# A change to a kernel

A Trainium2 kernel in Tile for eight cores. Each change is traced through the code before it is run; then its result is given, and at the end why.

## The inputs

From the reference program:

~~~python
kernel_name = 'mk_prb_d1_jaxref_r4_046dae'
~~~

The reference program's inputs, by name, type and shape, before any split over the cores:

~~~text
L0_attn_hidden_states: bfloat16 [2, 1024, 1024]
L0_attn_Wqkv: bfloat16 [3072, 1024]
L0_attn_q_ln_w: bfloat16 [1024]
L0_attn_q_ln_b: bfloat16 [1024]
L0_attn_k_ln_w: bfloat16 [1024]
L0_attn_k_ln_b: bfloat16 [1024]
L0_attn_Wout: bfloat16 [1024, 1024]
L0_ffn_weight_real: bfloat16 [1024, 1024]
L0_ffn_bias: bfloat16 [1024]
~~~

## The kernel

This version passes the check below.

~~~python
import numpy as np
import ml_dtypes
from concourse import act_sets, bass, mybir
BF = mybir.dt.bfloat16
F32 = mybir.dt.float32
AF = mybir.ActivationFunctionType
OP = mybir.AluOpType
AX = mybir.AxisListType
LN_EXP_SET = next(i for i, a in enumerate(act_sets.SETS) if a.name == "natural_log_exp_and_others")
P = 128
S = 1024
D = 1024
NB = 8
NCH = 4
HPC = 8
DT = 8
ISQ = 32.0 ** -0.5
EPS = 1e-5
MASK = -30000.0
GROUP8 = [list(range(8))]
def input_shard_spec():
    four = ("core_b", "hbm")
    return {
        "L0_attn_hidden_states": ("core_a", None, None),
        "L0_attn_Wout": (four, None),
        "L0_ffn_weight_real": (four, None),
        "L0_ffn_bias": (four,),
        "L0_attn_q_ln_w": (four,),
        "L0_attn_q_ln_b": (four,),
        "L0_attn_k_ln_w": (four,),
        "L0_attn_k_ln_b": (four,),
    }
def _split3(a):
    bf = ml_dtypes.bfloat16
    a = a.astype(np.float32)
    hi = a.astype(bf)
    r = a - hi.astype(np.float32)
    mid = r.astype(bf)
    lo = (r - mid.astype(np.float32)).astype(bf)
    return np.stack([hi, mid, lo], -1)
def _alibi_table():
    slopes = 2.0 ** (-(np.arange(1, 33, dtype=np.float32) * np.float32(0.25)))
    pos = np.arange(S, dtype=np.float32)
    t = np.zeros((8, P, NB, HPC, 3), ml_dtypes.bfloat16)
    for core in range(8):
        for h in range(HPC):
            t[core, :, :, h, :] = (
                _split3(np.float32(slopes[(core % 4) * HPC + h] / ISQ) * pos).reshape(NB, P, 3).transpose(1, 0, 2)
            )
    return t.reshape(8, P, NB * HPC * 3)
def _spread(tc, out, in_, stream):
    with tc.collective(replica_groups=GROUP8, shared_outs=[out], sems=1, stream=stream) as cc:
        (recv,) = cc.sems
        inc = cc.remote_dma_broadcast_einops(out, in_, remote_sem=recv, repeat="R p f -> S p R f")
        cc.wait_inc(recv, inc, acquire=[out])
def kernel(tc, ins, outs):
    nc = tc.nc
    out = outs[0]
    x = ins["L0_attn_hidden_states"]
    wqkv = ins["L0_attn_Wqkv"]
    pid = nc.sync.partition_id()
    grp = pid % 4
    pid_v = nc.vector.partition_id()
    base_v = (pid_v // 4) * 4
    col_v = (pid_v % 4) * 256
    pid_t = nc.tensor.partition_id()
    base_t = (pid_t // 4) * 4
    table = nc.inline_tensor(_alibi_table(), name="alibi_table")
    tri_d = nc.inline_tensor(
        np.tile(np.tril(np.full((P, P), MASK, np.float32), -1), (1, 2)).astype(ml_dtypes.bfloat16), name="tri_const"
    )
    ident_d = nc.inline_tensor(np.eye(P, dtype=ml_dtypes.bfloat16), name="ident_const")
    from contextlib import ExitStack
    with ExitStack() as st:
        con = st.enter_context(tc.sbuf_pool(name="con", bufs=1))
        wk = st.enter_context(tc.sbuf_pool(name="wk", bufs=2))
        w2 = st.enter_context(tc.sbuf_pool(name="w2", bufs=2))
        w4 = st.enter_context(tc.sbuf_pool(name="w4", bufs=4))
        pp = st.enter_context(tc.sbuf_pool(name="pp", bufs=8))
        psS = st.enter_context(tc.psum_pool(name="psS", bufs=2))
        psM = st.enter_context(tc.psum_pool(name="psM", bufs=2))
        psT = st.enter_context(tc.psum_pool(name="psT", bufs=1))
        psO = st.enter_context(tc.psum_pool(name="psO", bufs=1))
        ident = con.tile([P, P], BF, name="ident")
        xs = con.tile([P, NB, D], BF, name="xs")
        wraw = con.tile([P, 10, D], BF, name="wraw")
        xv = x[0].rearrange("(n p) d -> p n d", p=P)
        wf = ins["L0_ffn_weight_real"]
        wo = ins["L0_attn_Wout"]
        lnb = con.tile([P, 2, 512], BF, name="lnb")
        pad = con.tile([P, NB, 2, HPC, 64], BF, name="pad")
        tab = con.tile([P, NB, HPC, 3], BF, name="tab")
        tri = con.tile([P, 2 * P], BF, name="tri")
        bias = con.tile([1, 256], BF, name="bias")
        def load_x(i, n):
            nc.sync.dma_start(out=xs[:, i:i + n, :], in_=xv[:, i:i + n, :])
        def load_w(part):
            nc.sync.dma_start(
                out=wraw[:, 2 * part:2 * part + 2, :],
                in_=wqkv[bass.ds(grp * 256 + part * 1024, 256), :].rearrange("(j p) d -> p j d", p=P),
            )
        load_x(0, 1)
        nc.sync.dma_start(out=ident[:], in_=ident_d[:, :])
        load_x(1, 1)
        load_w(0)
        load_w(1)
        load_x(2, 2)
        nc.sync.dma_start(out=tab[:].rearrange("p a h s -> p (a h s)"),
                          in_=table[bass.ds(pid, 1), :, :].rearrange("o p f -> (o p) f"))
        nc.sync.dma_start(out=tri[:], in_=tri_d[:, :])
        load_w(2)
        for t, nm in enumerate(("q_ln_w", "k_ln_w", "q_ln_b", "k_ln_b")):
            nc.sync.dma_start(
                out=lnb[:, t // 2, (t % 2) * 256:(t % 2) * 256 + 256],
                in_=ins["L0_attn_" + nm][:].unsqueeze(0).broadcast_to([P, 256]),
            )
        load_x(4, 2)
        load_x(6, 2)
        nc.sync.dma_start(out=wraw[:, 6:8, :], in_=wf.rearrange("(j p) d -> p j d", p=P))
        nc.sync.dma_start(out=wraw[:, 8:10, :], in_=wo.rearrange("(j p) d -> p j d", p=P))
        nc.sync.dma_start(out=bias[:], in_=ins["L0_ffn_bias"][:].unsqueeze(0))
        ones1 = con.tile([1, P], BF, name="ones1")
        nc.gpsimd.memset(ones1[:], 1.0)
        nc.gpsimd.memset(pad[:, :, :, :, 32:64].rearrange("p a t h d -> p (a t) h d"), 0.0)
        nc.gpsimd.memset(pad[:, :, 0, :, 32:35], 1.0)
        nc.gpsimd.memset(pad[:, :, 1, :, 35:40], 1.0)
        nc.gpsimd.tensor_copy(pad[:, :, 1, :, 32:35], tab[:])
        nc.gpsimd.tensor_scalar(pad[:, :, 0, :, 35:38], tab[:], -1.0, None, OP.mult)
        epsb = con.tile([P, 1], F32, name="epsb")
        nc.vector.memset(epsb[:], EPS)
        nc.scalar.add_instruction(
            mybir.InstLoadActFuncSet(
                name=nc.get_next_instruction_name(), engine=mybir.EngineType.Activation,
                act_func_set_id=LN_EXP_SET, ins=[], outs=[],
            )
        )
        vaug = con.tile([P, NB, HPC, 33], BF, name="vaug")
        nc.gpsimd.memset(vaug[:], 1.0)
        xnT = con.tile([P, DT, S], BF, name="xnT")
        wT = con.tile([P, DT, 10 * P], BF, name="wT")
        QT = con.tile([P, 4, S], BF, name="QT")
        KT = con.tile([P, 4, S], BF, name="KT")
        def evac(eng, dst, src):
            if eng == "a":
                nc.scalar.copy(dst, src)
            else:
                nc.vector.tensor_copy(dst, src)
        def weight(part, eng):
            src = wraw[:, 2 * part:2 * part + 2, :]
            if part == 3:
                ws = wk.tile([P, 2, D], BF, name="wsc")
                asum = wk.tile([P, 2], F32, name="asum")
                for j in range(2):
                    nc.scalar.activation(ws[:, j, :], src[:, j, :], AF.Abs, accum_out=asum[:, j:j + 1])
                al = wk.tile([P, 2], F32, name="al")
                nc.vector.tensor_scalar(al[:], asum[:], 1.0 / D, None, OP.mult)
                sg = wk.tile([P, 2, D], BF, name="wsg")
                nc.scalar.activation(sg[:], src, AF.Sign)
                ws = wk.tile([P, 2, D], BF, name="wsc")
                for j in range(2):
                    nc.vector.tensor_scalar(ws[:, j, :], sg[:, j, :], al[:, j:j + 1], None, OP.mult)
                src = ws[:]
            tp = psS.tile([P, DT, 2, P], BF, name="sp")
            for j in range(2):
                for d in range(DT):
                    nc.tensor.transpose(tp[:, d, j, :], src[:, j, d * P:(d + 1) * P], ident[:])
            evac(eng, wT[:, :, part * 256:part * 256 + 256], tp[:].rearrange("p d j c -> p d (j c)"))
        def rstd_of(var_ap, shape, name):
            lv = w4.tile(shape, F32, name=name + "l")
            nc.scalar.activation(lv[:], var_ap, AF.Ln, bias=epsb[:])
            rs = w4.tile(shape, F32, name=name + "r")
            nc.scalar.activation(rs[:], lv[:], AF.Exp, scale=-0.5)
            return rs
        def xpair(c, eng):
            tp = psS.tile([P, DT, 2, P], BF, name="sp")
            for b in range(2):
                mv = w4.tile([P, 2], F32, name="xmv")
                bn = w4.tile([P, 2, 6], F32, name="xbn")
                for h in range(2):
                    nc.vector.bn_stats(bn[:, h, :], xs[:, 2 * c + b, h * 512:(h + 1) * 512])
                nc.vector.bn_aggr(mv[:], bn[:].rearrange("p a b -> p (a b)"))
                rs = rstd_of(mv[:, 1:2], [P, 1], "x")
                xn = w4.tile([P, D], BF, name="xn")
                nc.vector.tensor_scalar(xn[:], xs[:, 2 * c + b, :], mv[:, 0:1], rs[:], OP.subtract, OP.mult)
                for d in range(DT):
                    nc.tensor.transpose(tp[:, d, b, :], xn[:, d * P:(d + 1) * P], ident[:])
            evac(eng, xnT[:, :, c * 256:c * 256 + 256], tp[:].rearrange("p d j c -> p d (j c)"))
        def proj(ps_ap, i, w0, n):
            for d in range(DT):
                nc.tensor.matmul(
                    ps_ap, lhsT=xnT[:, d, i * P:(i + 1) * P], rhs=wT[:, d, w0:w0 + n],
                    start=(d == 0), stop=(d == DT - 1),
                )
        def qk_chunk(c):
            st_s = w4.tile([P, 24], F32, name="st_s")
            raws = []
            for b in range(2):
                i = 2 * c + b
                ps = psM.tile([P, 512], F32, name="pm")
                proj(ps[:], i, 0, 512)
                raw = w4.tile([P, 512], BF, name="raw")
                nc.vector.tensor_scalar(raw[:], ps[:], 8.0, -8.0, OP.min, OP.max)
                for t in range(2):
                    o = (2 * b + t) * 6
                    nc.vector.bn_stats(st_s[:, o:o + 6], raw[:, t * 256:(t + 1) * 256])
                raws.append(raw)
            st_a = w4.tile([P, 8, 24], F32, name="st_a")
            _spread(tc, st_a[:], st_s[:], "st")
            return raws, st_a
        def qk_finish(c, raws, st_a):
            mv = wk.tile([P, 4, 2], F32, name="qmv")
            stc = wk.tile([P, 4, 4, 6], F32, name="stc")
            nc.vector.tensor_copy(stc[:], st_a[:, bass.ds(base_v, 4), :].rearrange("p r (k s) -> p k r s", s=6))
            for k in range(4):
                nc.vector.bn_aggr(mv[:, k, :], stc[:, k].rearrange("p r s -> p (r s)"))
            rs = rstd_of(mv[:, :, 1:2].rearrange("p a b -> p (a b)"), [P, 4], "q")
            for b in range(2):
                i = 2 * c + b
                nrm = wk.tile([P, 512], BF, name="nrm")
                for t in range(2):
                    k = 2 * b + t
                    nc.vector.tensor_scalar(
                        nrm[:, t * 256:(t + 1) * 256], raws[b][:, t * 256:(t + 1) * 256],
                        mv[:, k, 0:1], rs[:, k:k + 1], OP.subtract, OP.mult,
                    )
                nw = wk.tile([P, 512], BF, name="nw")
                nc.vector.tensor_tensor(nw[:], nrm[:], lnb[:, 0, :], OP.mult)
                dst = pad[:, i, :, :, 0:32]
                nc.vector.tensor_tensor(
                    dst, nw[:].rearrange("p (t h d) -> p t h d", t=2, d=32),
                    lnb[:, 1, :].rearrange("p (t h d) -> p t h d", t=2, d=32), OP.add,
                )
            transposes(c, 1, KT)
            transposes(c, 0, QT)
        def transposes(c, t, dst):
            tp = psT.tile([P, 4, 256], BF, name="tp")
            for b in range(2):
                for pr in range(4):
                    nc.tensor.transpose(
                        tp[:, pr, b * P:(b + 1) * P],
                        pad[:, 2 * c + b, t, 2 * pr:2 * pr + 2, :].rearrange("p h d -> p (h d)"),
                        ident[:],
                    )
            nc.vector.tensor_copy(dst[:, :, c * 256:(c + 1) * 256], tp[:])
        def v_chunk(c):
            ps = psM.tile([P, 512], F32, name="pm")
            for b in range(2):
                proj(ps[:, b * 256:(b + 1) * 256], 2 * c + b, 512, 256)
            nc.vector.tensor_scalar(
                vaug[:, 2 * c:2 * c + 2, :, 0:32],
                ps[:].rearrange("p (b h d) -> p b h d", b=2, d=32), 8.0, -8.0, OP.min, OP.max,
            )
        def attention(c):
            q0 = c * 256
            osb = wk.tile([P, 2, HPC, 32], BF, name="osb")
            for pr in range(4):
                O = psO.tile([P, 2, 2, 33], F32, name="O")
                for j in range(c + 1):
                    diag = j == c
                    sp = psS.tile([P, 2, 512], F32, name="sp")
                    pt = pp.tile([P, 2, 512], BF, name="pt")
                    if diag:
                        for h in range(2):
                            nc.tensor.matmul(
                                sp[:, h, 0:256], lhsT=ident[:], rhs=tri[:], start=True, stop=False, skip_group_check=True,
                            )
                    for kk in range(2):
                        kb = 2 * j + kk
                        for h in range(2):
                            r = slice(64 * h, 64 * h + 64)
                            if not diag:
                                dst = sp[:, h, kk * 256:kk * 256 + 256]
                            elif kk == 0:
                                dst = sp[:, h, :].rearrange("p (t c) -> p t c", t=2)[:, :, 0:P]
                            else:
                                dst = sp[:, h, P:2 * P]
                            lo = P if (diag and kk == 1) else 0
                            nc.tensor.matmul(
                                dst, lhsT=KT[r, pr, kb * P:(kb + 1) * P], rhs=QT[r, pr, q0 + lo:q0 + 256],
                                start=not diag, stop=True, skip_group_check=True,
                            )
                    n = 384 if diag else 512
                    nc.scalar.activation(pt[:, :, 0:n], sp[:, :, 0:n], AF.Exp, scale=ISQ)
                    for kk in range(2):
                        kb = 2 * j + kk
                        for qb in range(2):
                            if kb > 2 * c + qb:
                                continue
                            off = (P if kk else 256 * qb) if diag else kk * 256 + qb * P
                            for h in range(2):
                                nc.tensor.matmul(
                                    O[:, qb, h, :], lhsT=pt[:, h, off:off + P], rhs=vaug[:, kb, 2 * pr + h, :],
                                    start=(kb == 0 and qb == 0 and h == 0), stop=(kb == 2 * c + qb),
                                    skip_group_check=True,
                                )
                rc = w4.tile([P, 2, 2, 1], F32, name="rc")
                nc.vector.reciprocal(rc[:], O[:, :, :, 32:33])
                nc.vector.tensor_tensor(
                    osb[:, :, 2 * pr:2 * pr + 2, :], O[:, :, :, 0:32], rc[:].broadcast_to([P, 2, 2, 32]), OP.mult
                )
            tp = psT.tile([P, 2, 256], BF, name="tp")
            for g in range(2):
                for qb in range(2):
                    nc.tensor.transpose(
                        tp[:, g, qb * P:(qb + 1) * P],
                        osb[:, qb, 4 * g:4 * g + 4, :].rearrange("p h d -> p (h d)"), ident[:],
                    )
            ot = wk.tile([P, 512], BF, name="ot")
            nc.vector.tensor_copy(ot[:], tp[:].rearrange("p a b -> p (a b)"))
            oall = w2.tile([P, 8, 512], BF, name="oall")
            _spread(tc, oall[:], ot[:], "o")
            return oall
        def finish(c, oall):
            ps = psM.tile([P, 512], F32, name="pm")
            for qb in range(2):
                po = ps[:, qb * 256:(qb + 1) * 256]
                i = 2 * c + qb
                nc.tensor.matmul(po, lhsT=ones1[:], rhs=bias[:], start=True, stop=False)
                for d in range(DT):
                    nc.tensor.matmul(po, lhsT=xnT[:, d, i * P:(i + 1) * P], rhs=wT[:, d, 768:1024], start=False, stop=False)
                for dt in range(DT):
                    o = (dt % 2) * 256 + qb * P
                    nc.tensor.matmul(
                        po, lhsT=oall[:, bass.ds(base_t + dt // 2, 1), o:o + P].rearrange("p o f -> p (o f)"),
                        rhs=wT[:, dt, 1024:1280], start=False, stop=(dt == DT - 1),
                    )
            fin = wk.tile([P, 512], BF, name="fin")
            nc.vector.tensor_tensor(
                fin[:].rearrange("p (a b) -> p a b", a=2), ps[:].rearrange("p (a b) -> p a b", a=2),
                xs[:, 2 * c:2 * c + 2, bass.ds(col_v, 256)], OP.add
            )
            allf = w2.tile([P, 8, 512], BF, name="allf")
            _spread(tc, allf[:], fin[:], "out")
            for b in range(2):
                for qb in range(2):
                    t0 = c * 256 + qb * P
                    nc.sync.dma_start(
                        out=out[b, t0:t0 + P, :].rearrange("p (r e) -> p r e", r=4),
                        in_=allf[:, 4 * b:4 * b + 4, qb * 256:(qb + 1) * 256],
                    )
        pend = [None] * NCH
        oalls = [None] * NCH
        xpair(0, "v")
        weight(0, "a")
        weight(1, "v")
        pend[0] = qk_chunk(0)
        xpair(1, "a")
        pend[1] = qk_chunk(1)
        weight(2, "a")
        v_chunk(0)
        qk_finish(0, *pend[0])
        oalls[0] = attention(0)
        xpair(2, "a")
        pend[2] = qk_chunk(2)
        v_chunk(1)
        qk_finish(1, *pend[1])
        oalls[1] = attention(1)
        xpair(3, "v")
        pend[3] = qk_chunk(3)
        v_chunk(2)
        qk_finish(2, *pend[2])
        oalls[2] = attention(2)
        weight(3, "v")
        weight(4, "v")
        v_chunk(3)
        qk_finish(3, *pend[3])
        finish(0, oalls[0])
        finish(1, oalls[1])
        oalls[3] = attention(3)
        finish(2, oalls[2])
        finish(3, oalls[3])
~~~

## The check

Each version is built for the chip and then run in the instruction-level simulator with its race detector on. The run must end, and the outputs must be finite and agree with the reference within bounds. A version can fail by a data race, a semaphore race, a deadlock, NaN or inf, wrong values, a read of memory that it has not written, or a refusal by the build. The simulator fills memory that was never written with NaN and refuses most reads of bytes that still belong to an earlier tile. Tile gives a tile its slot at its first write; tiles of one tag take their slots in the order in which the code first writes them, while other ready work may be reordered; a deadlock over slots is found when the kernel is built.

## Change 1, to the kernel above

~~~diff
--- before.py
+++ after.py
@@ -94,21 +94,23 @@
         bias = con.tile([1, 256], BF, name="bias")
         def load_x(i, n):
             nc.sync.dma_start(out=xs[:, i:i + n, :], in_=xv[:, i:i + n, :])
-        def load_w(part):
+        def load_w(part, j, n):
             nc.sync.dma_start(
-                out=wraw[:, 2 * part:2 * part + 2, :],
-                in_=wqkv[bass.ds(grp * 256 + part * 1024, 256), :].rearrange("(j p) d -> p j d", p=P),
+                out=wraw[:, 2 * part + j:2 * part + j + n, :],
+                in_=wqkv[bass.ds(grp * 256 + part * 1024 + j * P, n * P), :].rearrange("(j p) d -> p j d", p=P),
             )
         load_x(0, 1)
         nc.sync.dma_start(out=ident[:], in_=ident_d[:, :])
         load_x(1, 1)
-        load_w(0)
-        load_w(1)
+        load_w(0, 0, 1)
+        load_w(0, 1, 1)
+        load_w(1, 0, 1)
+        load_w(1, 1, 1)
         load_x(2, 2)
         nc.sync.dma_start(out=tab[:].rearrange("p a h s -> p (a h s)"),
                           in_=table[bass.ds(pid, 1), :, :].rearrange("o p f -> (o p) f"))
         nc.sync.dma_start(out=tri[:], in_=tri_d[:, :])
-        load_w(2)
+        load_w(2, 0, 2)
         for t, nm in enumerate(("q_ln_w", "k_ln_w", "q_ln_b", "k_ln_b")):
             nc.sync.dma_start(
                 out=lnb[:, t // 2, (t % 2) * 256:(t % 2) * 256 + 256],
@@ -145,94 +147,120 @@
                 nc.scalar.copy(dst, src)
             else:
                 nc.vector.tensor_copy(dst, src)
-        def weight(part, eng):
-            src = wraw[:, 2 * part:2 * part + 2, :]
-            if part == 3:
-                ws = wk.tile([P, 2, D], BF, name="wsc")
-                asum = wk.tile([P, 2], F32, name="asum")
+        def flip(src, dst, c0, eng, early):
+            if early:
+                tp = psS.tile([P, DT, 2, P], BF, name="sp")
                 for j in range(2):
-                    nc.scalar.activation(ws[:, j, :], src[:, j, :], AF.Abs, accum_out=asum[:, j:j + 1])
-                al = wk.tile([P, 2], F32, name="al")
-                nc.vector.tensor_scalar(al[:], asum[:], 1.0 / D, None, OP.mult)
-                sg = wk.tile([P, 2, D], BF, name="wsg")
-                nc.scalar.activation(sg[:], src, AF.Sign)
-                ws = wk.tile([P, 2, D], BF, name="wsc")
+                    for d in range(DT):
+                        nc.tensor.transpose(tp[:, d, j, :], src(j)[:, d * P:(d + 1) * P], ident[:])
+                    yield
+                evac(eng, dst[:, :, c0:c0 + 256], tp[:].rearrange("p d j c -> p d (j c)"))
+                yield
+            else:
                 for j in range(2):
-                    nc.vector.tensor_scalar(ws[:, j, :], sg[:, j, :], al[:, j:j + 1], None, OP.mult)
-                src = ws[:]
-            tp = psS.tile([P, DT, 2, P], BF, name="sp")
+                    tp = psT.tile([P, DT, P], BF, name="tp")
+                    for d in range(DT):
+                        nc.tensor.transpose(tp[:, d, :], src(j)[:, d * P:(d + 1) * P], ident[:])
+                        if d == 3:
+                            yield
+                    evac(eng, dst[:, :, c0 + j * P:c0 + (j + 1) * P], tp[:])
+                    yield
+        def g_weight(part, eng, early):
+            yield from flip(lambda j: wraw[:, 2 * part + j, :], wT, part * 256, eng, early)
+        fsgn = con.tile([P, 2, D], BF, name="fsgn")
+        def sign_weight():
+            asum = w4.tile([P, 2], F32, name="asum")
             for j in range(2):
-                for d in range(DT):
-                    nc.tensor.transpose(tp[:, d, j, :], src[:, j, d * P:(d + 1) * P], ident[:])
-            evac(eng, wT[:, :, part * 256:part * 256 + 256], tp[:].rearrange("p d j c -> p d (j c)"))
+                nc.scalar.activation(fsgn[:, j, :], wraw[:, 6 + j, :], AF.Abs, accum_out=asum[:, j:j + 1])
+                yield
+            al = w4.tile([P, 2], F32, name="al")
+            nc.vector.tensor_scalar(al[:], asum[:], 1.0 / D, None, OP.mult)
+            for j in range(2):
+                nc.scalar.activation(wraw[:, 6 + j, :], wraw[:, 6 + j, :], AF.Sign)
+                yield
+                nc.vector.tensor_scalar(wraw[:, 6 + j, :], wraw[:, 6 + j, :], al[:, j:j + 1], None, OP.mult)
         def rstd_of(var_ap, shape, name):
             lv = w4.tile(shape, F32, name=name + "l")
             nc.scalar.activation(lv[:], var_ap, AF.Ln, bias=epsb[:])
             rs = w4.tile(shape, F32, name=name + "r")
             nc.scalar.activation(rs[:], lv[:], AF.Exp, scale=-0.5)
             return rs
-        def xpair(c, eng):
-            tp = psS.tile([P, DT, 2, P], BF, name="sp")
+        xn_of = {}
+        def g_norm(c):
+            mvs, rss = [], []
             for b in range(2):
                 mv = w4.tile([P, 2], F32, name="xmv")
                 bn = w4.tile([P, 2, 6], F32, name="xbn")
                 for h in range(2):
                     nc.vector.bn_stats(bn[:, h, :], xs[:, 2 * c + b, h * 512:(h + 1) * 512])
+                    yield
                 nc.vector.bn_aggr(mv[:], bn[:].rearrange("p a b -> p (a b)"))
-                rs = rstd_of(mv[:, 1:2], [P, 1], "x")
+                mvs.append(mv)
+                rss.append(rstd_of(mv[:, 1:2], [P, 1], "x"))
+            for b in range(2):
                 xn = w4.tile([P, D], BF, name="xn")
-                nc.vector.tensor_scalar(xn[:], xs[:, 2 * c + b, :], mv[:, 0:1], rs[:], OP.subtract, OP.mult)
-                for d in range(DT):
-                    nc.tensor.transpose(tp[:, d, b, :], xn[:, d * P:(d + 1) * P], ident[:])
-            evac(eng, xnT[:, :, c * 256:c * 256 + 256], tp[:].rearrange("p d j c -> p d (j c)"))
-        def proj(ps_ap, i, w0, n):
+                nc.vector.tensor_scalar(
+                    xn[:], xs[:, 2 * c + b, :], mvs[b][:, 0:1], rss[b][:], OP.subtract, OP.mult
+                )
+                xn_of[2 * c + b] = xn
+                yield
+        def g_xflip(c, eng, early):
+            yield from flip(lambda j: xn_of[2 * c + j][:], xnT, c * 256, eng, early)
+        def proj(ps_ap, i, w0, n, every, first=True, last=True):
             for d in range(DT):
                 nc.tensor.matmul(
                     ps_ap, lhsT=xnT[:, d, i * P:(i + 1) * P], rhs=wT[:, d, w0:w0 + n],
-                    start=(d == 0), stop=(d == DT - 1),
+                    start=(first and d == 0), stop=(last and d == DT - 1),
                 )
-        def qk_chunk(c):
-            st_s = w4.tile([P, 24], F32, name="st_s")
-            raws = []
-            for b in range(2):
-                i = 2 * c + b
-                ps = psM.tile([P, 512], F32, name="pm")
-                proj(ps[:], i, 0, 512)
-                raw = w4.tile([P, 512], BF, name="raw")
-                nc.vector.tensor_scalar(raw[:], ps[:], 8.0, -8.0, OP.min, OP.max)
-                for t in range(2):
-                    o = (2 * b + t) * 6
-                    nc.vector.bn_stats(st_s[:, o:o + 6], raw[:, t * 256:(t + 1) * 256])
-                raws.append(raw)
-            st_a = w4.tile([P, 8, 24], F32, name="st_a")
-            _spread(tc, st_a[:], st_s[:], "st")
-            return raws, st_a
-        def qk_finish(c, raws, st_a):
-            mv = wk.tile([P, 4, 2], F32, name="qmv")
-            stc = wk.tile([P, 4, 4, 6], F32, name="stc")
-            nc.vector.tensor_copy(stc[:], st_a[:, bass.ds(base_v, 4), :].rearrange("p r (k s) -> p k r s", s=6))
+                if d % every == every - 1:
+                    yield
+        raws, st_a = {}, {}
+        st_s = {}
+        def g_qk(c, b):
+            i = 2 * c + b
+            if b == 0:
+                st_s[c] = w4.tile([P, 24], F32, name="st_s")
+            ps = psM.tile([P, 512], F32, name="pm")
+            yield from proj(ps[:], i, 0, 512, 2)
+            raw = w4.tile([P, 512], BF, name="raw")
+            nc.vector.tensor_scalar(raw[:], ps[:], 8.0, -8.0, OP.min, OP.max)
+            raws[i] = raw
+            for t in range(2):
+                o = (2 * b + t) * 6
+                nc.vector.bn_stats(st_s[c][:, o:o + 6], raw[:, t * 256:(t + 1) * 256])
+            if b == 1:
+                st_a[c] = w4.tile([P, 8, 24], F32, name="st_a")
+                _spread(tc, st_a[c][:], st_s[c][:], "st")
+            yield
+        def g_ln(c):
+            mv = w4.tile([P, 4, 2], F32, name="qmv")
+            stc = w4.tile([P, 4, 4, 6], F32, name="stc")
+            nc.vector.tensor_copy(
+                stc[:], st_a[c][:, bass.ds(base_v, 4), :].rearrange("p r (k s) -> p k r s", s=6)
+            )
             for k in range(4):
                 nc.vector.bn_aggr(mv[:, k, :], stc[:, k].rearrange("p r s -> p (r s)"))
             rs = rstd_of(mv[:, :, 1:2].rearrange("p a b -> p (a b)"), [P, 4], "q")
+            yield
             for b in range(2):
                 i = 2 * c + b
                 nrm = wk.tile([P, 512], BF, name="nrm")
                 for t in range(2):
                     k = 2 * b + t
                     nc.vector.tensor_scalar(
-                        nrm[:, t * 256:(t + 1) * 256], raws[b][:, t * 256:(t + 1) * 256],
+                        nrm[:, t * 256:(t + 1) * 256], raws[i][:, t * 256:(t + 1) * 256],
                         mv[:, k, 0:1], rs[:, k:k + 1], OP.subtract, OP.mult,
                     )
+                yield
                 nw = wk.tile([P, 512], BF, name="nw")
                 nc.vector.tensor_tensor(nw[:], nrm[:], lnb[:, 0, :], OP.mult)
-                dst = pad[:, i, :, :, 0:32]
                 nc.vector.tensor_tensor(
-                    dst, nw[:].rearrange("p (t h d) -> p t h d", t=2, d=32),
+                    pad[:, i, :, :, 0:32], nw[:].rearrange("p (t h d) -> p t h d", t=2, d=32),
                     lnb[:, 1, :].rearrange("p (t h d) -> p t h d", t=2, d=32), OP.add,
                 )
-            transposes(c, 1, KT)
-            transposes(c, 0, QT)
-        def transposes(c, t, dst):
+                yield
+        def g_heads(c, t, eng):
+            dst = KT if t else QT
             tp = psT.tile([P, 4, 256], BF, name="tp")
             for b in range(2):
                 for pr in range(4):
@@ -241,89 +269,45 @@
                         pad[:, 2 * c + b, t, 2 * pr:2 * pr + 2, :].rearrange("p h d -> p (h d)"),
                         ident[:],
                     )
-            nc.vector.tensor_copy(dst[:, :, c * 256:(c + 1) * 256], tp[:])
-        def v_chunk(c):
+                yield
+            evac(eng, dst[:, :, c * 256:(c + 1) * 256], tp[:])
+            yield
+        def g_v(c):
             ps = psM.tile([P, 512], F32, name="pm")
             for b in range(2):
-                proj(ps[:, b * 256:(b + 1) * 256], 2 * c + b, 512, 256)
+                yield from proj(ps[:, b * 256:(b + 1) * 256], 2 * c + b, 512, 256, 4)
             nc.vector.tensor_scalar(
                 vaug[:, 2 * c:2 * c + 2, :, 0:32],
                 ps[:].rearrange("p (b h d) -> p b h d", b=2, d=32), 8.0, -8.0, OP.min, OP.max,
             )
-        def attention(c):
-            q0 = c * 256
-            osb = wk.tile([P, 2, HPC, 32], BF, name="osb")
-            for pr in range(4):
-                O = psO.tile([P, 2, 2, 33], F32, name="O")
-                for j in range(c + 1):
-                    diag = j == c
-                    sp = psS.tile([P, 2, 512], F32, name="sp")
-                    pt = pp.tile([P, 2, 512], BF, name="pt")
-                    if diag:
-                        for h in range(2):
-                            nc.tensor.matmul(
-                                sp[:, h, 0:256], lhsT=ident[:], rhs=tri[:], start=True, stop=False, skip_group_check=True,
-                            )
-                    for kk in range(2):
-                        kb = 2 * j + kk
-                        for h in range(2):
-                            r = slice(64 * h, 64 * h + 64)
-                            if not diag:
-                                dst = sp[:, h, kk * 256:kk * 256 + 256]
-                            elif kk == 0:
-                                dst = sp[:, h, :].rearrange("p (t c) -> p t c", t=2)[:, :, 0:P]
-                            else:
-                                dst = sp[:, h, P:2 * P]
-                            lo = P if (diag and kk == 1) else 0
-                            nc.tensor.matmul(
-                                dst, lhsT=KT[r, pr, kb * P:(kb + 1) * P], rhs=QT[r, pr, q0 + lo:q0 + 256],
-                                start=not diag, stop=True, skip_group_check=True,
-                            )
-                    n = 384 if diag else 512
-                    nc.scalar.activation(pt[:, :, 0:n], sp[:, :, 0:n], AF.Exp, scale=ISQ)
-                    for kk in range(2):
-                        kb = 2 * j + kk
-                        for qb in range(2):
-                            if kb > 2 * c + qb:
-                                continue
-                            off = (P if kk else 256 * qb) if diag else kk * 256 + qb * P
-                            for h in range(2):
-                                nc.tensor.matmul(
-                                    O[:, qb, h, :], lhsT=pt[:, h, off:off + P], rhs=vaug[:, kb, 2 * pr + h, :],
-                                    start=(kb == 0 and qb == 0 and h == 0), stop=(kb == 2 * c + qb),
-                                    skip_group_check=True,
-                                )
-                rc = w4.tile([P, 2, 2, 1], F32, name="rc")
-                nc.vector.reciprocal(rc[:], O[:, :, :, 32:33])
-                nc.vector.tensor_tensor(
-                    osb[:, :, 2 * pr:2 * pr + 2, :], O[:, :, :, 0:32], rc[:].broadcast_to([P, 2, 2, 32]), OP.mult
-                )
-            tp = psT.tile([P, 2, 256], BF, name="tp")
-            for g in range(2):
-                for qb in range(2):
-                    nc.tensor.transpose(
-                        tp[:, g, qb * P:(qb + 1) * P],
-                        osb[:, qb, 4 * g:4 * g + 4, :].rearrange("p h d -> p (h d)"), ident[:],
-                    )
-            ot = wk.tile([P, 512], BF, name="ot")
-            nc.vector.tensor_copy(ot[:], tp[:].rearrange("p a b -> p (a b)"))
-            oall = w2.tile([P, 8, 512], BF, name="oall")
-            _spread(tc, oall[:], ot[:], "o")
-            return oall
-        def finish(c, oall):
+            yield
+        oall, pfin = {}, {}
+        def g_ffn(c):
             ps = psM.tile([P, 512], F32, name="pm")
+            pfin[c] = ps
             for qb in range(2):
                 po = ps[:, qb * 256:(qb + 1) * 256]
-                i = 2 * c + qb
-                nc.tensor.matmul(po, lhsT=ones1[:], rhs=bias[:], start=True, stop=False)
+                nc.tensor.matmul(po, lhsT=ones1[:], rhs=bias[:], start=(qb == 0), stop=False, skip_group_check=True)
                 for d in range(DT):
-                    nc.tensor.matmul(po, lhsT=xnT[:, d, i * P:(i + 1) * P], rhs=wT[:, d, 768:1024], start=False, stop=False)
+                    i = 2 * c + qb
+                    nc.tensor.matmul(
+                        po, lhsT=xnT[:, d, i * P:(i + 1) * P], rhs=wT[:, d, 768:1024],
+                        start=False, stop=False, skip_group_check=True,
+                    )
+                    if d % 4 == 3:
+                        yield
+        def g_out(c):
+            ps = pfin[c]
+            for qb in range(2):
+                po = ps[:, qb * 256:(qb + 1) * 256]
                 for dt in range(DT):
                     o = (dt % 2) * 256 + qb * P
                     nc.tensor.matmul(
-                        po, lhsT=oall[:, bass.ds(base_t + dt // 2, 1), o:o + P].rearrange("p o f -> p (o f)"),
-                        rhs=wT[:, dt, 1024:1280], start=False, stop=(dt == DT - 1),
-                    )
+                        po, lhsT=oall[c][:, bass.ds(base_t + dt // 2, 1), o:o + P].rearrange("p o f -> p (o f)"),
+                        rhs=wT[:, dt, 1024:1280], start=False, stop=(dt == DT - 1), skip_group_check=True,
+                    )
+                    if dt % 4 == 3:
+                        yield
             fin = wk.tile([P, 512], BF, name="fin")
             nc.vector.tensor_tensor(
                 fin[:].rearrange("p (a b) -> p a b", a=2), ps[:].rearrange("p (a b) -> p a b", a=2),
@@ -338,34 +322,141 @@
                         out=out[b, t0:t0 + P, :].rearrange("p (r e) -> p r e", r=4),
                         in_=allf[:, 4 * b:4 * b + 4, qb * 256:(qb + 1) * 256],
                     )
-        pend = [None] * NCH
-        oalls = [None] * NCH
-        xpair(0, "v")
-        weight(0, "a")
-        weight(1, "v")
-        pend[0] = qk_chunk(0)
-        xpair(1, "a")
-        pend[1] = qk_chunk(1)
-        weight(2, "a")
-        v_chunk(0)
-        qk_finish(0, *pend[0])
-        oalls[0] = attention(0)
-        xpair(2, "a")
-        pend[2] = qk_chunk(2)
-        v_chunk(1)
-        qk_finish(1, *pend[1])
-        oalls[1] = attention(1)
-        xpair(3, "v")
-        pend[3] = qk_chunk(3)
-        v_chunk(2)
-        qk_finish(2, *pend[2])
-        oalls[2] = attention(2)
-        weight(3, "v")
-        weight(4, "v")
-        v_chunk(3)
-        qk_finish(3, *pend[3])
-        finish(0, oalls[0])
-        finish(1, oalls[1])
-        oalls[3] = attention(3)
-        finish(2, oalls[2])
-        finish(3, oalls[3])
+            yield
+        sps, pts, osbs, ots, Os = {}, {}, {}, {}, {}
+        def scores(c, pr, j):
+            q0 = c * 256
+            diag = j == c
+            sp = psS.tile([P, 2, 512], F32, name="sp")
+            if diag:
+                for h in range(2):
+                    nc.tensor.matmul(
+                        sp[:, h, 0:256], lhsT=ident[:], rhs=tri[:], start=True, stop=False, skip_group_check=True,
+                    )
+            for kk in range(2):
+                kb = 2 * j + kk
+                for h in range(2):
+                    r = slice(64 * h, 64 * h + 64)
+                    if not diag:
+                        dst = sp[:, h, kk * 256:kk * 256 + 256]
+                    elif kk == 0:
+                        dst = sp[:, h, :].rearrange("p (t c) -> p t c", t=2)[:, :, 0:P]
+                    else:
+                        dst = sp[:, h, P:2 * P]
+                    lo = P if (diag and kk == 1) else 0
+                    nc.tensor.matmul(
+                        dst, lhsT=KT[r, pr, kb * P:(kb + 1) * P], rhs=QT[r, pr, q0 + lo:q0 + 256],
+                        start=not diag, stop=True, skip_group_check=True,
+                    )
+            pt = pp.tile([P, 2, 512], BF, name="pt")
+            n = 384 if diag else 512
+            nc.scalar.activation(pt[:, :, 0:n], sp[:, :, 0:n], AF.Exp, scale=ISQ)
+            pts[c, pr, j] = pt
+        def weigh(c, pr, j):
+            diag = j == c
+            g = pr // 2
+            if j == 0 and pr % 2 == 0:
+                Os[c] = psO.tile([P, 2, 4, 33], F32, name="O")
+            O = Os[c]
+            pt = pts.pop((c, pr, j))
+            for kk in range(2):
+                kb = 2 * j + kk
+                for qb in range(2):
+                    if kb > 2 * c + qb:
+                        continue
+                    off = (P if kk else 256 * qb) if diag else kk * 256 + qb * P
+                    for h in range(2):
+                        nc.tensor.matmul(
+                            O[:, qb, (pr % 2) * 2 + h, :], lhsT=pt[:, h, off:off + P], rhs=vaug[:, kb, 2 * pr + h, :],
+                            start=(pr % 2 == 0 and kb == 0 and qb == 0 and h == 0), stop=(kb == 2 * c + qb),
+                            skip_group_check=True,
+                        )
+            if j == c and pr % 2 == 1:
+                rc = w4.tile([P, 2, 4, 1], F32, name="rc")
+                nc.vector.reciprocal(rc[:], O[:, :, :, 32:33])
+                osb = w4.tile([P, 2, 4, 32], BF, name="osb")
+                nc.vector.tensor_tensor(osb[:], O[:, :, :, 0:32], rc[:].broadcast_to([P, 2, 4, 32]), OP.mult)
+                osbs[c, g] = osb
+        def merge(c, g):
+            if g == 0:
+                ots[c] = wk.tile([P, 2, 256], BF, name="ot")
+            tp = psM.tile([P, 2, P], BF, name="pm")
+            for qb in range(2):
+                nc.tensor.transpose(tp[:, qb, :], osbs[c, g][:, qb].rearrange("p h d -> p (h d)"), ident[:])
+            nc.vector.tensor_copy(ots[c][:, g, :], tp[:].rearrange("p a b -> p (a b)"))
+            if g == 1:
+                oall[c] = w2.tile([P, 8, 512], BF, name="oall")
+                _spread(tc, oall[c][:], ots[c][:].rearrange("p a b -> p (a b)"), "o")
+        queue = []
+        done = set()
+        def pump(n):
+            while n > 0 and queue:
+                tag, gen = queue[0]
+                try:
+                    next(gen)
+                    n -= 1
+                except StopIteration:
+                    queue.pop(0)
+                    done.add(tag)
+        def require(*tags):
+            while any(t not in done for t in tags):
+                assert queue, tags
+                pump(1)
+        def run(gen):
+            for _ in gen:
+                pass
+        with tc.manual_schedule(engines={
+            mybir.EngineType.PE, mybir.EngineType.DVE, mybir.EngineType.Activation, mybir.EngineType.Pool,
+        }):
+            run(g_norm(0))
+            run(g_xflip(0, "v", True))
+            run(g_weight(0, "a", True))
+            run(g_weight(1, "v", True))
+            run(g_norm(1))
+            run(g_qk(0, 0))
+            run(g_qk(0, 1))
+            run(g_xflip(1, "a", True))
+            run(g_weight(2, "a", True))
+            run(g_v(0))
+            run(g_qk(1, 0))
+            run(g_ln(0))
+            run(g_heads(0, 1, "a"))
+            run(g_heads(0, 0, "a"))
+            run(g_qk(1, 1))
+            queue += [
+                ("norm2", g_norm(2)), ("v1", g_v(1)), ("xf2", g_xflip(2, "v", False)), ("ln1", g_ln(1)),
+                ("qk2a", g_qk(2, 0)), ("kt1", g_heads(1, 1, "v")), ("qt1", g_heads(1, 0, "v")),
+                ("norm3", g_norm(3)), ("qk2b", g_qk(2, 1)),
+                ("v2", g_v(2)), ("xf3", g_xflip(3, "v", False)), ("ln2", g_ln(2)), ("qk3a", g_qk(3, 0)),
+                ("kt2", g_heads(2, 1, "v")), ("qt2", g_heads(2, 0, "v")), ("qk3b", g_qk(3, 1)),
+                ("sgn", sign_weight()), ("v3", g_v(3)),
+                ("w3", g_weight(3, "v", False)), ("ln3", g_ln(3)),
+                ("w4", g_weight(4, "v", False)), ("kt3", g_heads(3, 1, "v")), ("qt3", g_heads(3, 0, "v")),
+                ("ffn0", g_ffn(0)), ("out0", g_out(0)), ("ffn1", g_ffn(1)), ("out1", g_out(1)),
+                ("ffn2", g_ffn(2)), ("out2", g_out(2)), ("ffn3", g_ffn(3)),
+            ]
+            steps = [(c, pr, j) for c in range(NCH) for pr in range(4) for j in range(c + 1)]
+            rate = {0: 3, 1: 3, 2: 2, 3: 2}
+            def ready(k):
+                c, pr, j = steps[k]
+                if c and pr == 0 and j == 0:
+                    require(f"qt{c}", f"v{c}")
+            late = []
+            for k in range(2):
+                scores(*steps[k])
+            for k, st_ in enumerate(steps):
+                if k + 2 < len(steps):
+                    ready(k + 2)
+                    scores(*steps[k + 2])
+                for m in late:
+                    merge(*m)
+                late = []
+                weigh(*st_)
+                c, pr, j = st_
+                if j == c and pr % 2 == 1:
+                    late.append((c, pr // 2))
+                pump(rate[c])
+            for m in late:
+                merge(*m)
+            pump(10 ** 6)
+            run(g_out(3))
~~~

### Trace

1. The hunks in order.
 - `load_w(part, j, n)` splits the DMAs for parts 0 and 1 into 128-row pieces of `wraw`.
 - `weight`, `xpair`, `qk_chunk`, `qk_finish`, `transposes`, `v_chunk`, `attention` and `finish` become generators. They touch tags `sp`, `tp`, `pm`, `O`, `raw`, `xn`, `st_s`, `st_a`, `stc`, `qmv`, `osb`, `ot`, `oall`, `fin`, plus a new constant tile `fsgn`.
 - `sign_weight` works in place on `wraw[:, 6:8]`.
 - `O` now holds two head pairs, and `merge` transposes into tag `pm`.
 - A `queue` with `pump`/`require` orders the code inside `tc.manual_schedule` for PE, DVE, Activation and Pool.

2. Loads. `load_w(0, 1, 1)` writes `wraw[:, 1:2, :]` from rows `grp*256+128`, 128 of them. Formerly j=1 took the same rows. `load_w(2, 0, 2)` equals the old form. All six slices still have a writer.

3. PSUM space. `sp` is 8*2*128*2 = 4096 B, two banks, times 2 = 4. `pm` is 2 banks, `tp` (2048 B at most) 1, and `O` 2*4*33*4 = 1056 B, 1. Eight banks in total, exactly the chip's count.
 SBUF: the `con` tiles come to about 116 KiB with `fsgn`, `wk` 8, `w2` 32, `w4` about 20, `pp` 16. That is about 192 KiB against roughly 208 usable.

4. `O` accumulation. Start is set only for `pr % 2 == 0 and kb == 0 and qb == 0 and h == 0`. Does the odd `pr` add to stale data? The Trainium skill's PSUM page states that a start clears the bits of the whole 2 KiB bank for the quadrants written, and that a later matmul overwrites where the bit is clear. The odd pair's columns 2 and 3 are first touched after that clear, so their first write overwrites and the later ones add. No second start comes before `reciprocal` reads all four heads.

5. `g_ffn`: `start=(qb == 0)` on the bias. The qb=1 half starts on cleared bits and overwrites, then FFN and output matmuls accumulate into both halves. `g_v` does start a second group in one bank, but the b=0 group has finished adding by then.

6. Slots in program order. The queue head runs to its end before the next generator, so at most one queue generator holds a `tp` or a `pm`. `merge` takes `pm`, not `tp`; with two `pm` slots, one open queue tile plus one merge tile fit. `pfin[c]` spans `g_ffn` to `g_out`, adjacent in the queue except for `ffn3`. That one stays open over the final `merge(3, 1)`: two tiles again. Late `flip` uses `tp`, so `sp` in the loop belongs to `scores` alone, each consumed by an Exp right after.

7. Other rotations.
 - `raw` has 4 slots: block 4 (`qk2a`) reuses block 0's, last read in `g_ln(0)`, which ran before the queue. Block 6 (`qk3a`) needs `ln1`, also earlier.
 - `xn`: `norm2` reuses chunk 0's, already flipped; `norm3` follows `xflip(1)`.
 - `st_a` has four chunks in four slots.
 - `pt`: at most three live in eight.

8. Pump count. Yields: norm 6, v 5, late flip 4, ln 5, qk 5, heads 3, sgn 4, ffn 4, out 5. Cumulative ends: `qt1` 31, `v2` 47, `qt2` 67, `v3` 81, `qt3` 100, `ffn0` 104, `out0` 109, `out1` 118, `ffn2` 122, `out2` 127, `ffn3` 131. A `require` overshoots by one, because `pump(1)` pops the finished generator and still takes a step.
 - k=0, 1: 6 steps. k=2: `ready(4)` needs `qt1`, so 32, then 35. k=9 ends at 56.
 - k=10 requires `qt2`: 68, then 71. k=21 ends at 94.
 - k=22 requires `qt3`: 101, then 103. k=23 ends at 105.
 QT, KT and vaug of each chunk are thus written in code before its first `scores` or `weigh`.

9. Is `oall[c]` present when `g_out(c)` indexes it? `out2` starts past 122, at k=32. `merge(2, 1)` runs at k=24, so the key exists. `g_out(3)` runs after the last `merge`.

10. `oall` has two slots. `merge(2, 1)` at k=24 makes the third tile with the pump at 105, so `out0` has emitted only one of its matmul quarters. The write into `oall[2]` must therefore wait for PE instructions that come later in the code. Is that a cycle? PE's instructions in between are the merge transposes, `weigh`, `scores` and the rest of `out0`; they read `osb`, `pt`, KT/QT, `oall[0]` and `wT`, none of them `oall[2]`. DVE's copy into `ots` does not read it either. The first PE reader of `oall[2]` is `out2`, at k=32. After k=24 the next printed collective is the `out` spread in `out0`'s last step, which follows the release. With order kept per engine the waiting spread holds up nobody that `out0` needs, so it clears. Which engine carries the collective's ready signal and `wait_inc` is not printed, and it is open whether a wait placed on PE or DVE would close the cycle.

11. The fourth tile: `oall[3]` needs `out1` done (118), reached at k=30. `merge(3, 1)` comes after k=39, so nothing is left to wait for.

12. `sign_weight`. Both Abs passes read `wraw` before either Sign overwrites it, and `asum` is F32. Sign and the multiply write exactly the range they read, so the overlap is whole rather than partial. The last multiply sits after the last yield and is emitted when the generator ends, before `w3`. The values match the old `wsg`/`wsc` path.

13. `merge` layout: `ots[:, g, qb*128+...]` gives flat column g*256 + qb*128, which `o = (dt % 2) * 256 + qb * P` reads. `osb` `[P,2,4,32]` per g flattens `(h d)` to 128, as before. The `ot` slot of chunk 2 waits on chunk 0's spread, long issued.

14. Operands. The transposes write bf16 to PSUM as before, evacuation is by ACT or DVE, and Pool touches no PSUM in the new code. `st_s` is filled over all 24 columns by both b before its spread. In `g_ln`, `st_a[c]` is keyed by an earlier `g_qk(c, 1)`: `ln1` after the pre-queue `qk(1,1)`, `ln2` after `qk2b`, `ln3` after `qk3b`.

15. Weighing: no printed line yields a wrong value or an unwritten read. The riskiest new access is the spread into `oall[2]` before `out0` is fully emitted. It closes through `("out0", g_out(0))`, whose remaining PE matmuls depend on nothing behind that spread. The remaining doubt is a deadlock through the unseen engine placement of collective waits under the manual order. The forecast is a pass.

Verdict before the run: it passes the check (chance of passing: 70 in 100).

### Result

The version passed the check.

## Why change 1 passed

A near version deadlocked:

~~~text
concourse.bass_interp.DeadlockException: Deadlock detected!
Tile tp_798 (needed by I-799, InstMatmult from kernel.py::385) is waiting for a slot of tag 'tp' (without tag= or offset=, a tile's tag is its name) of pool 'psT' (bufs=1); all of that tag's slots are held by tp_785.
If the tiles on a line above must be live at the same time, raise bufs= for their tag or give some of them another tag.
Core 0, ins I-800, InstMatmult from kernel.py::385 deadlocked waiting for instruction I-799, InstMatmult from kernel.py::385 to start in instruction I-800
[cut]
~~~

From that version to this one:

~~~diff
--- before.py
+++ after.py
@@ -381,5 +381,5 @@
             if g == 0:
                 ots[c] = wk.tile([P, 2, 256], BF, name="ot")
-            tp = psT.tile([P, 2, P], BF, name="tp")
+            tp = psM.tile([P, 2, P], BF, name="pm")
             for qb in range(2):
                 nc.tensor.transpose(tp[:, qb, :], osbs[c, g][:, qb].rearrange("p h d -> p (h d)"), ident[:])
~~~

The weakest place is `merge`, which is emitted in the middle of a queue generator. `manual_schedule` keeps PE in code order, so a PSUM tile left half-written at a `yield` keeps its slot until PE instructions emitted later finish it.

Recount: after k=7 the pump stands at 50. `xf3` covers steps 48 to 51, and step 50 is the `if d == 3: yield` of j=1. Four transposes of a `tp` tile are emitted, while the other four and the evacuation come later. At k=8 `merge(1, 0)` follows.

The near version took its tile by `psT.tile([P, 2, P], BF, name="tp")` from `bufs=1`. Its message says `tp_798` waits while `tp_785` holds the slot. That `tp_785` is this flip tile is likely, not stated; id spacing fits (four transposes, one `scores`, `ot`, then `tp_798`). PE waits for a release that comes later in PE's own order.

Here `psM.tile([P, 2, P], BF, name="pm")` draws on two slots. The merge points stand at 32, 38, 50, 74, 86, 105, 121 and 131. At 38 (`qk2b`), 105 (`out0`), 121 (`ffn2`) and 131 (`ffn3`) one `pm` is open, otherwise none, so the merge tile always fits.

The rule comes from the message and the code. The near version yields no program for a chip.

The trace in hindsight. Step 1 is false on one point: `attention` does not become a generator; its parts `scores`, `weigh` and `merge` are plain functions without a `yield`. Step 6 decided it: "with two `pm` slots, one open queue tile plus one merge tile fit". It did not work out the pump position at which a `tp` merge would have stuck: 50, inside `xf3`. Step 8's pump positions, recounted, agree, as do step 10's 105 and step 11's k=30.

Step 10 left a doubt on unprinted placement: "a wait placed on PE or DVE would close the cycle". For the wait it is settled (the engine of the ready signal stays unprinted, and the pass shows only that it closed no cycle): `wait_inc` by default executes nothing and holds no engine; later accesses to the `acquire=` buffer wait for the count. The first such PE reader of the third `oall` is `out2`, at k=32, after all of `out0` and `out1` is emitted.

To carry over. When generators that yield with a PSUM tile half-written are interleaved under a fixed engine order, list at each insertion point which tiles of the inserted code's tag are still open, and compare that count plus one with the tag's `bufs`.
